# A change to a kernel

A Trainium2 kernel in raw Bass. Each change is traced through the code before it is run; then its result is given, and at the end why.

## The inputs

From the reference program:

~~~python
kernel_name = 'mk_decoder_postln_d1_seqx_r4_70ca60'
~~~

The reference program's inputs, by name, type and shape:

~~~text
x: float32 [64, 256, 256]
ctx_1024: float32 [64, 77, 256]
L0_attn_Wq: float32 [256, 256]
L0_attn_bq: float32 [256]
L0_attn_Wk: float32 [256, 256]
L0_attn_bk: float32 [256]
L0_attn_Wv: float32 [256, 256]
L0_attn_bv: float32 [256]
L0_attn_Wp: float32 [256, 256]
L0_attn_bp: float32 [256]
L0_ffn_weight: float32 [256, 256]
~~~

## The kernel

This version passes the check below. Parts that the changes do not touch are left out, as marked.

~~~python
from contextlib import ExitStack
import concourse.bass as bass
from concourse import mybir
F32 = mybir.dt.float32
F32R = mybir.dt.float32r
BF16 = mybir.dt.bfloat16
ALU = mybir.AluOpType
ACT = mybir.ActivationFunctionType
AX = mybir.AxisListType
P = 128
HEADS = 16
DH = 16
QUADS = 4
# ... lines 14 to 22 stand in the diff
    B, S, E = x.shape
    C = ctx_in.shape[1]
    NP = B // PB
    T = S // P
    KT = PB * T
    EC = E // P
    TOK = PB * S
    CP = 80
    SCALE = float(DH) ** -0.5
    assert (T, EC, KT, TOK, HEADS * DH) == (2, 2, 4, 512, E) and 6 * QUADS == SLOTS and NP >= 5
# ... lines 33 to 35 left out
    with ExitStack() as ctx:
        def sb(name, shape, dt=F32):
            return ctx.enter_context(nc.sbuf_tensor(name, shape, dt))
        def bank(name):
            return ctx.enter_context(nc.psum_tensor(name, [P, 512], F32))
        class Signal:
            def __init__(self, name, per, step=1):
                self.sem = ctx.enter_context(nc.semaphore(name))
                self.per, self.step = per, step
            def value(self, pair, k):
                return pair * (self.per * self.step) + k * self.step
        def need(eng, signal, pair, k):
            v = signal.value(pair, k)
            if isinstance(v, int) and v <= 0:
                return
            eng.wait_ge(signal.sem, v)
        def need_apart(eng, signal, pair, k):
            v = signal.value(pair, k)
            if isinstance(v, int):
                return need(eng, signal, pair, k)
            v = eng.to_reg(v)
            eng.wait_ge(cst, CONSTANTS)
            eng.wait_ge(signal.sem, v)
        ps_av, ps_head = bank("ps_av"), bank("ps_head")
        ps_tail, ps_max, ps_st = ([bank(f"{n}{i}") for i in range(2)] for n in ("ps_tail", "ps_max", "ps_st"))
        ident = sb("ident", [P, P])
        ident_b = sb("ident_b", [P, P], BF16)
        causal_b = sb("causal_b", [P, 4, P], BF16)
# ... lines 64 to 66 left out
        zeros = sb("zeros", [P, PB * T * 4])
# ... lines 68 to 71 left out
        bqk = sb("bqk", [P, 2, EC])
        bv_col = sb("bv_col", [P, EC])
        bv_bc = sb("bv_bc", [P, EC, P])
        bp_row = sb("bp_row", [1, E])
        bias_bc = sb("bias_bc", [P, E])
        wf_abs = sb("wf_abs", [P, 1])
        fscale = sb("fscale", [P, 1])
        wf_half = sb("wf_half", [P, 2])
# ... lines 80 to 93 stand in the diff
        ctxT = sb("ctxT", [P, PB * EC, CP])
        y_sb = sb("y_sb", [P, QUADS, PB, S])
        rden = sb("rden", [P, KT, HEADS])
        yn = sb("yn", [P, KT, E])
        ynT_hi = sb("ynT_hi", [P, EC, TOK], F32R)
        ynT_lo = sb("ynT_lo", [P, EC, TOK], F32R)
# ... lines 100 to 107 left out
        h1T = sb("h1T", [P, EC, TOK])
# ... lines 109 to 113 left out
        p2T = sb("p2T", [C, TOK])
        h2 = sb("h2", [P, KT, E])
        h2T_hi = sb("h2T_hi", [P, EC, TOK], F32R)
        h2T_lo = sb("h2T_lo", [P, EC, TOK], F32R)
        o_sb = sb("o_sb", [P, KT, E])
        wf_q, wf_n = h1[:, 0:EC, :], h1[:, EC:2 * EC, :]
        W_IN = 16 * 9
        w_in = Signal("w_in", 1, W_IN)
        x_in = Signal("x_in", 1, 16)
# ... lines 123 to 129 stand in the diff
        mm_max, mm_st, mm_av = Signal("mm_max", SLOTS), Signal("mm_st", SLOTS), Signal("mm_av", 8)
        mm_y, mm_ynT, mm_proj = Signal("mm_y", 4), Signal("mm_ynT", 2), Signal("mm_proj", 2)
        mm_h1T, mm_sc, mm_pT = Signal("mm_h1T", 2), Signal("mm_sc", 1), Signal("mm_pT", 1)
        mm_xav, mm_h2T, mm_ffn = Signal("mm_xav", 2), Signal("mm_h2T", 2), Signal("mm_ffn", 2)
        xT_hi_ok, qk_hi_ok, v_ok = Signal("xT_hi_ok", 2), Signal("qk_hi_ok", 4), Signal("v_ok", 2)
# ... lines 135 to 154 stand in the diff
        block = ctx.enter_context(nc.Block())
        def run(eng, iteration):
            iteration(-1, load=True, head=True)
            iteration(0, load=True, head=True, main=True)
            iteration(1, load=True, head=True, main=True, tail=True)
            iteration(2, load=True, head=True, main=True, tail=True, late=True)
            with eng.Fori(3, NP - 2) as p:
                iteration(p, load=True, head=True, main=True, tail=True, late=True)
            iteration(NP - 2, head=True, main=True, tail=True, late=True)
            iteration(NP - 1, main=True, tail=True, late=True)
            iteration(NP, tail=True, late=True)
            iteration(NP + 1, late=True)
        def max_unit(p, s, main, head):
            if s + LEAD < SLOTS:
# ... lines 169 to 183 stand in the diff
        PROJ_SLOT, PROJ_READ_SLOT = {12: 0, 13: 1}, {12: 0, 13: 1}
        CTXT_SLOT, CTXT_READ_SLOT = 13, 13.5
        STATS_SLOT, POW_SLOT = {13.5: 0, 22: 1, 28.5: 2}, {14: 0, 24: 1, 29: 2}
        NORM_SLOT = {14: (0, 0), 15: (0, 1), 24.5: (1, 0), 25: (1, 1), 30.5: (2, 0), 36.5: (2, 1)}
        H1T_SLOT, H1T_READ_SLOT = 16.5, 16.5
        SCORE_SLOT, SCORE_MAX_SLOT, SOFTMAX_SLOT = 18, 18, 19.5
        PT_SLOT, PT_READ_SLOT, RSUM_SLOT = 20, 20.5, 21
        XAV_SLOT, XAV_READ_SLOT = 22, {22: (0, 1)}
        H2T_SLOT, H2T_HI_SLOT, H2T_LO_SLOT = 26.5, 26.5, 26.5
        FFN_SLOT, FFN_READ_SLOT = {28: 0, 28.5: 1}, {28: 0, 28.5: 1}
# ... lines 194 to 201 stand in the diff
            for i, w in enumerate((wq, wk, wv, wp, wf)):
                sp.dma_start(w_raw[:, i], w.rearrange("(c p) e -> p c e", p=P)).then_inc(w_in.sem, 16)
            with nc.allow_non_contiguous_dma(reason="biases by partition"):
                for i, b in enumerate((bq, bk)):
# ... lines 206 to 221 stand in the diff
                        need_apart(sp, mm_xT, p + 1, 2)
                        sp.dma_start(xt[:, :, :], x_tiles[:, bass.ds((p + 2) * KT, KT), :])\
                            .then_inc(x_in.sem, 16)
                    if s == RES_SLOT and tail:
                        need_apart(sp, z_ok, p - 2, 2)
                        sp.dma_start(xres[:, :, :], x_tiles[:, bass.ds((p - 1) * KT, KT), :])\
                            .then_inc(xres_in.sem, 16)
                        need_apart(sp, mm_xav, p - 2, 2)
                        sp.dma_start(ctx_sb[:, :, :], ctx_rows[:, bass.ds((p - 1) * PB, PB), :])\
                            .then_inc(ctx_landed.sem, 16)
# ... lines 232 to 239 stand in the diff
                        if q < 3 and head:
                            copy_stack(q, i, p + 1)
                    for pair, a in stages(p, s, tail, late):
                        if a == STORE_SLOT:
                            for b in range(PB):
                                need_apart(sp, norm_ok, pair, 5 + b)
                                sp.dma_start(out_tiles[:, bass.ds(pair * KT + T * b, T), :],
                                             o_sb[:, T * b:T * b + T, :]).then_inc(out_done[b].sem, 16)
            run(sp, iteration)
            for b in range(PB):
                sp.wait_ge(out_done[b].sem, 16 * NP)
        @block.gpsimd
        def _(pool):
            pool.memset(ident[:, :], 0.0).then_inc(cst, 1)
            pool.memset(ident_b[:, :], 0.0).then_inc(cst, 1)
            pool.memset(causal_b[:, :, :], 0.0).then_inc(cst, 1)
# ... lines 256 to 258 left out
            pool.memset(zeros[:, :], 0.0).then_inc(cst, 1)
            pool.wait_ge(cst, 7)
            for m in (ident, ident_b):
                pool.affine_select(out=m[:, :], in_=m[:, :], compare_op=ALU.not_equal, fill=1.0, base=0,
                                   pattern=[[-1, P]], channel_multiplier=1).then_inc(cst, 1)
            pool.affine_select(out=causal_b[:, :, :], in_=causal_b[:, :, :], compare_op=ALU.is_ge, fill=NEG,
                               base=0, pattern=[[0, 4], [-1, P]], channel_multiplier=1).then_inc(cst, 1)
            for b in range(PB):
                for t in range(T):
                    k = T * b + t
                    pool.affine_select(out=xmask[:, k, :], in_=xmask[:, k, :], compare_op=ALU.is_ge,
                                       fill=-1.0e9, base=P * t, pattern=[[-1, C]],
                                       channel_multiplier=1).then_inc(cst, 1)
# ... lines 272 to 280 stand in the diff
                                           pattern=[[0, n], [1, P]], channel_multiplier=-1)\
                            .then_inc(sel_ok.sem, 1)
                    unit = max_unit(p, s, main, head)
# ... lines 284 to 295 stand in the diff
                    if s == BIAS_SLOT and tail:
                        need(pool, xres_in, p - 1, 1)
                        if isinstance(p, int) and p == 1:
                            pool.wait_ge(prep_lo, 5)
# ... lines 300 to 312 stand in the diff
                            need(pool, var_ok, pair, ln + 1)
                            pool.tensor_tensor(out=rstd[:, :], in0=vareps[:, :], in1=neg_half[:, :],
                                               op=ALU.pow).then_inc(rstd_ok.sem, 1)
                            need(pool, rstd_ok, pair, ln + 1)
                            pool.tensor_tensor(out=shift[:, :], in0=negmean[:, :], in1=rstd[:, :],
                                               op=ALU.mult).then_inc(shift_ok.sem, 1)
            run(pool, iteration)
        @block.scalar
        def _(act):
            for i in range(5):
                act.wait_ge(prep_mm, i + 2)
                dst = wfT if i == 4 else wT_hi[i]
                act.activation(dst[:, :, :].rearrange("p c e -> p (c e)"), ps_tail[0][:, :] if i % 2 else ps_head[:, :],
                               ACT.Copy).then_inc(prep_hi, 1)
            def normalize(pair, ln, b, dst):
                need(act, shift_ok, pair, ln + 1)
                for k in (T * b, T * b + 1):
                    last = act.activation(dst[:, k, :], zs[ln % 2][:, k, :], ACT.Identity, bias=shift[:, k:k + 1],
                                          scale=rstd[:, k:k + 1])
                last.then_inc(norm_ok.sem, 1)
            def after_attention(pair, a):
# ... lines 334 to 338 left out
                if a == YNT_HI_SLOT:
                    for c in range(EC):
                        need(act, mm_ynT, pair, c + 1)
                        act.activation(ynT_hi[:, c, :], ps_tail[c][:, :], ACT.Copy).then_inc(ynT_hi_ok.sem, 1)
                if a == CTXT_READ_SLOT:
                    need(act, mm_ctxT, pair, 1)
                    act.activation(ctxT[:, :, 0:C],
                                   ps_tail[0][:, 0:PB * EC * CP].rearrange("p (n c) -> p n c", c=CP)[:, :, 0:C],
                                   ACT.Copy).then_inc(ctxT_ok.sem, 1)
                if a == H1T_READ_SLOT:
                    for c in range(EC):
                        need(act, mm_h1T, pair, c + 1)
                        act.activation(h1T[:, c, :], ps_tail[c][:, :], ACT.Copy).then_inc(h1T_ok.sem, 1)
# ... lines 352 to 358 left out
                if a == PT_READ_SLOT:
                    need(act, mm_pT, pair, 1)
                    act.activation(p2T[:, :], ps_tail[1][0:C, :], ACT.Copy).then_inc(p2T_ok.sem, 1)
                if a == H2T_HI_SLOT:
                    for c in range(EC):
                        need(act, mm_h2T, pair, c + 1)
                        act.activation(h2T_hi[:, c, :], ps_tail[c][:, :], ACT.Copy).then_inc(h2T_hi_ok.sem, 1)
            def iteration(p, load=False, head=False, main=False, tail=False, late=False):
                for s in range(SLOTS):
                    if main:
                        q = s // 6
                        need(act, mm_st, p, s + 1)
                        need(act, mm_av, p, 2 * q - 2)
                        act.activation(probs[:, q % 2, s % 6, :], ps_st[s % 2][:, :], ACT.Exp,
                                       scale=SCALE).then_inc(exp_ok.sem, 1)
                    yq = {8: 0, 14: 1, 20: 2, 2: 3}.get(s)
                    if yq is not None and (tail if yq == 3 else main):
# ... lines 376 to 378 left out
                        act.activation(y_sb[:, yq, :, :].rearrange("p b s -> p (b s)"), ps_av[:, :],
                                       ACT.Copy).then_inc(y_ok.sem, 1)
                    if s in MT_SLOT and (main if MT_SLOT[s] else head):
                        q, pair = MT_SLOT[s], p + (MT_SLOT[s] == 0)
                        need(act, mm_mT, pair, q + 1)
                        need(act, mrow_in[(q - 1) % 4], pair - (q == 0), 1)
# ... lines 385 to 396 stand in the diff
                            c = XT_HI_SLOT[t]
                            need(act, mm_xT, p + 1, c + 1)
                            act.activation(xT_hi[:, c, :], ps_head[:, :], ACT.Copy).then_inc(xT_hi_ok.sem, 1)
                        if t in QK_HI_SLOT and head:
                            c, i = QK_HI_SLOT[t]
                            n = 2 * c + i + 1
# ... lines 403 to 409 stand in the diff
                            need(act, mm_v, p, b + 1)
                            need(act, mm_av, p - 1, 7 + b)
                            act.activation(v_ext[:, T * b:T * b + T, :, 0:DH].rearrange("p t h d -> p (t h) d"),
                                           ps_head[:, :].rearrange("p (n d) -> p n d", d=DH),
                                           ACT.Copy).then_inc(v_ok.sem, 1)
            run(act, iteration)
        @block.vector
        def _(dve):
            steps = [0]
            def step(ins):
# ... lines 420 to 427 stand in the diff
            dve.wait_ge(w_in.sem, W_IN)
            step(dve.tensor_reduce(wf_abs[:, :], w_raw[:, 4], axis=AX.XY, op=ALU.add,
                                   apply_absolute_value=True))
            dve.wait_ge(prep_mm, 1)
            step(dve.tensor_scalar(fscale[:, :], ps_av[:, 0:1], 1.0 / (E * E), EPS, ALU.mult, ALU.max))
            for i, half in enumerate((0.5, -0.5)):
# ... lines 434 to 436 left out
            step(dve.tensor_tensor(out=wf_q, in0=wf_q, in1=wf_n, op=ALU.subtract))
            for c in range(EC):
                step(dve.tensor_scalar(bv_bc[:, c, :], ones[:, :], bv_col[:, c:c + 1], None, ALU.mult))
            for i in range(4):
                dve.wait_ge(prep_hi, i + 1)
                dve.tensor_tensor(out=wT_lo[i][:, :, :].rearrange("p c e -> p (c e)"),
                                  in0=ps_tail[0][:, :] if i % 2 else ps_head[:, :],
                                  in1=wT_hi[i][:, :, :].rearrange("p c e -> p (c e)").bitcast(F32),
                                  op=ALU.subtract).then_inc(prep_lo, 1)
            dve.wait_ge(prep_mm, 7)
            dve.tensor_copy(bias_bc[:, :], ps_av[:, 0:E]).then_inc(prep_lo, 1)
            def statistics(pair, ln):
                for b in range(PB):
                    need(dve, z_ok, pair, 2 * ln + 1 + b)
                    for k in (T * b, T * b + 1):
                        last = dve.bn_stats(bnst[:, k, :], zs[ln % 2][:, k, :])
                last.then_inc(stats_ok.sem, 1)
                need_apart(dve, stats_ok, pair, ln + 1)
# ... lines 455 to 458 left out
                dve.tensor_scalar(vareps[:, :], mv[:, :, 1], EPS, None, ALU.add)
                dve.tensor_scalar(negmean[:, :], mv[:, :, 0], -1.0, None, ALU.mult).then_inc(var_ok.sem, 1)
            def after_attention(pair, a):
                if a == H2T_LO_SLOT:
                    for c in range(EC):
                        need(dve, h2T_hi_ok, pair, c + 1)
                        dve.tensor_tensor(out=h2T_lo[:, c, :], in0=ps_tail[c][:, :],
                                          in1=h2T_hi[:, c, :].bitcast(F32), op=ALU.subtract)\
                            .then_inc(h2T_lo_ok.sem, 1)
                if a in FFN_READ_SLOT:
                    b = FFN_READ_SLOT[a]
                    need(dve, mm_ffn, pair, b + 1)
                    for k in (T * b, T * b + 1):
                        last = dve.scalar_tensor_tensor(
                            out=zs[0][:, k, :], in0=ps_tail[b][:, (k % T) * E:(k % T + 1) * E],
                            scalar=fscale[:, 0:1], in1=h2[:, k, :], op0=ALU.mult, op1=ALU.add)
                    last.then_inc(z_ok.sem, 1)
                if a in DIVIDE_SLOT:
                    for k in DIVIDE_SLOT[a]:
                        need(dve, mm_y, pair, k + 1)
                        y3 = ps_tail[k % 2][:, :].rearrange("p (h d) -> p h d", d=HW)
                        dve.reciprocal(rden[:, k, :].unsqueeze(2), y3[:, :, DH:DH + 1])\
                            .then_inc(rden_ok.sem, 1)
                        need(dve, rden_ok, pair, k + 1)
                        dve.tensor_tensor(out=yn[:, k, :].rearrange("p (h d) -> p h d", d=DH),
                                          in0=y3[:, :, 0:DH],
                                          in1=rden[:, k, :].unsqueeze(2).to_broadcast([P, HEADS, DH]),
                                          op=ALU.mult).then_inc(yn_ok.sem, 1)
                if a == YNT_LO_SLOT:
                    for c in range(EC):
                        need(dve, ynT_hi_ok, pair, c + 1)
                        dve.tensor_tensor(out=ynT_lo[:, c, :], in0=ps_tail[c][:, :],
                                          in1=ynT_hi[:, c, :].bitcast(F32), op=ALU.subtract)\
                            .then_inc(ynT_lo_ok.sem, 1)
                if a in PROJ_READ_SLOT:
                    b = PROJ_READ_SLOT[a]
                    need(dve, mm_proj, pair, b + 1)
                    need(dve, xres_ok, pair, 1)
                    need(dve, norm_ok, pair - 1, 6)
                    dve.tensor_tensor(out=zs[0][:, T * b:T * b + T, :].rearrange("p t e -> p (t e)"),
                                      in0=ps_tail[b][:, :],
                                      in1=xres[:, T * b:T * b + T, :].rearrange("p t e -> p (t e)"),
                                      op=ALU.add).then_inc(z_ok.sem, 1)
                if a == SCORE_MAX_SLOT:
                    need(dve, mm_sc, pair, 1)
                    dve.tensor_tensor(out=sc[:, :, :],
                                      in0=ps_tail[0][:, 0:KT * CP].rearrange("p (k c) -> p k c", c=CP)[:, :, 0:C],
                                      in1=xmask[:, :, :], op=ALU.add).then_inc(sc_ok.sem, 1)
                    need(dve, sc_ok, pair, 1)
                    dve.tensor_reduce(nmx[:, :], sc[:, :, :], axis=AX.X, op=ALU.max, negate=True)\
# ... lines 509 to 512 left out
                if a in XAV_READ_SLOT:
                    need(dve, rsum_ok, pair, 1)
                    for b in XAV_READ_SLOT[a]:
                        need(dve, mm_xav, pair, b + 1)
                        for k in (T * b, T * b + 1):
                            last = dve.scalar_tensor_tensor(
                                out=zs[1][:, k, :], in0=ps_tail[b][:, (k % T) * E:(k % T + 1) * E],
                                scalar=rsum[:, k:k + 1], in1=h1[:, k, :], op0=ALU.mult, op1=ALU.add)
                        last.then_inc(z_ok.sem, 1)
                if a in STATS_SLOT:
                    statistics(pair, STATS_SLOT[a])
            def iteration(p, load=False, head=False, main=False, tail=False, late=False):
                for s in range(SLOTS):
# ... lines 526 to 543 stand in the diff
                        if t in XT_LO_SLOT and head:
                            c = XT_LO_SLOT[t]
                            need(dve, xT_hi_ok, p + 1, c + 1)
# ... lines 547 to 563 stand in the diff
            def three_passes(dst, st_hi, st_lo, mv_hi, mv_lo, chunks):
                n = 0
                for c in range(chunks):
                    for a, m in ((st_hi, mv_hi), (st_hi, mv_lo), (st_lo, mv_hi)):
                        last = pe.matmul(dst, a(c), m(c), start=(n == 0), stop=(n == 3 * chunks - 1))
                        n += 1
                return last
            pe.wait_ge(cst, 9)
            pe.wait_ge(vcst, 4)
            pe.matmul(ps_av[:, 0:1], ones[:, :], wf_abs[:, :], start=True, stop=True).then_inc(prep_mm, 1)
            pe.wait_ge(w_in.sem, W_IN)
            def transpose_weights(i, src):
                dst = ps_tail[0] if i % 2 else ps_head
# ... lines 577 to 585 left out
            pe.wait_ge(vcst, 12)
            pe.wait_ge(prep_lo, 4)
            transpose_weights(4, wf_q)
            n = 0
            for c in range(EC):
                for part in (wT_hi[3], wT_lo[3]):
                    pe.matmul(ps_av[:, 0:E], bv_bc[:, c, :], part[:, c, :].bitcast(F32), start=(n == 0), stop=False)
                    n += 1
# ... lines 594 to 599 stand in the diff
                    need(pe, h2T_lo_ok, pair, 2)
                    for t in range(T):
                        tok = slice((T * b + t) * P, (T * b + t + 1) * P)
                        n = 0
                        for c in range(EC):
                            for part in (h2T_hi, h2T_lo):
# ... lines 606 to 609 left out
                if a in HEADS_SLOT:
                    for k in HEADS_SLOT[a]:
                        b, t = k // T, k % T
# ... lines 613 to 618 left out
                        for q in range(QUADS):
# ... lines 620 to 629 left out
                if a in PROJ_SLOT:
                    b = PROJ_SLOT[a]
                    need(pe, ynT_lo_ok, pair, 2)
                    for t in range(T):
                        tok = slice((T * b + t) * P, (T * b + t + 1) * P)
# ... lines 635 to 638 left out
                if a == CTXT_SLOT:
                    need(pe, ctx_landed, pair, 1)
                    need(pe, z_ok, pair, 1)
                    for b in range(PB):
# ... lines 643 to 655 left out
                if a == SCORE_SLOT:
                    need(pe, h1T_ok, pair, 2)
                    for k in range(KT):
                        for c in range(EC):
                            last = pe.matmul(ps_tail[0][:, k * CP:k * CP + C], h1T[:, c, k * P:(k + 1) * P],
                                             ctxT[:, (k // T) * EC + c, 0:C], start=(c == 0), stop=(c == EC - 1))
# ... lines 662 to 667 left out
                if a == XAV_SLOT:
                    need(pe, p2T_ok, pair, 1)
                    for b in range(PB):
                        for t in range(T):
                            k = T * b + t
                            last = pe.matmul(ps_tail[b][:, t * E:(t + 1) * E], p2T[:, k * P:(k + 1) * P],
                                             ctx_sb[:, b, :], start=True, stop=True)
                        last.then_inc(mm_xav.sem, 1)
                if a == H2T_SLOT:
                    need(pe, norm_ok, pair, 4)
                    for c in range(EC):
                        for k in range(KT):
# ... lines 680 to 740 stand in the diff
                                                 tile_position=(0, HW * j))
                        last.then_inc(mm_av.sem, 1)
                    if s in MT_SLOT and (main if MT_SLOT[s] else head):
                        q, pair = MT_SLOT[s], p + (MT_SLOT[s] == 0)
                        need(pe, negmax_ok, pair, q + 1)
                        need(pe, y_ok, pair, q - 1)
                        for b in range(PB):
# ... lines 748 to 754 stand in the diff
                            after_attention(pair, a)
                        if t in XT_SLOT and head:
                            c = XT_SLOT[t]
                            if c == 0:
                                need(pe, x_in, p + 1, 1)
                                need(pe, v_ok, p, 2)
                            else:
                                need(pe, xT_lo_ok, p + 1, 1)
                            for k in range(KT):
                                last = pe.transpose(ps_head[:, k * P:(k + 1) * P], xt[:, k, c * P:(c + 1) * P],
                                                    ident[:, :])
                            last.then_inc(mm_xT.sem, 1)
                        if t in QK_SLOT and head:
                            c, i = QK_SLOT[t]
                            n = 2 * c + i + 1
# ... lines 770 to 776 stand in the diff
                                         lambda k: xT_hi[:, k, :], lambda k: xT_lo[:, k, :], EC)\
                                .then_inc(mm_qk.sem, 1)
# ... lines 779 to 785 stand in the diff
                                tok = slice((T * b + tile) * P, (T * b + tile + 1) * P)
                                last = three_passes(ps_head[:, tile * E:(tile + 1) * E],
                                                    lambda c: xT_hi[:, c, tok], lambda c: xT_lo[:, c, tok],
                                                    lambda c: wT_hi[2][:, c, :], lambda c: wT_lo[2][:, c, :], EC)
                            last.then_inc(mm_v.sem, 1)
# ... lines 791 to 809 left out
~~~

## The check

Each version is built for the chip and then run in the instruction-level simulator with its race detector on. The run must end, and the outputs must be finite and agree with the reference within bounds. A version can fail by a data race, a semaphore race, a deadlock, NaN or inf, wrong values, a read of memory that it has not written, or a refusal by the build. The simulator fills memory that was never written with NaN and refuses most reads of bytes that still belong to an earlier tile.

## Change 1, to the kernel above

~~~diff
--- before.py
+++ after.py
@@ -14,9 +14,11 @@
 PB = 2
 SLOTS = 24
 HW = 32
-NPARTS = 6
+NPARTS = 3
 KROWS = NPARTS * DH
-LEAD = 10
+HALF = P // 2
+PAIRS_H = HEADS // 2
+LEAD = 11
 NEG = -1.0e30
 EPS = 1e-5
 def decoder_layer(nc, x, ctx_in, wq, bq, wk, bk, wv, bv, wp, bp, wf, out):
@@ -80,14 +82,13 @@
         xt = sb("xt", [P, KT, E])
         xT_hi = sb("xT_hi", [P, EC, TOK], F32R)
         xT_lo = sb("xT_lo", [P, EC, TOK], F32R)
-        parts = [sb(f"parts{i}", [P, EC, NPARTS, TOK], BF16) for i in range(2)]
-        rest = sb("rest", [P, 2, TOK])
-        stack = [sb(f"stack{i}", [P, HEADS, TOK], BF16) for i in range(2)]
+        parts = [sb(f"parts{i}", [P, EC, NPARTS, TOK], F32R) for i in range(2)]
+        stack = [sb(f"stack{i}", [P, PAIRS_H, TOK]) for i in range(2)]
+        ones_t = sb("ones_t", [P, TOK])
         v_ext = sb("v_ext", [P, KT, HEADS, HW])
-        rowmax = sb("rowmax", [P, 2, PB, T, 4])
-        rowmax2 = sb("rowmax2", [P, 2, PB, 4])
-        negmax = sb("negmax", [P, PB, T, 2, 4], BF16)
-        negmax_t = sb("negmax_t", [8, TOK], BF16)
+        rowmax = sb("rowmax", [P, 2, PB, T, 2, 2])
+        negmax = sb("negmax", [P, PB, T, 2, 2, 2], BF16)
+        negmax_t = sb("negmax_t", [8, TOK])
         probs = sb("probs", [P, 2, 6, 512])
         xres = sb("xres", [P, KT, E])
         ctx_sb = sb("ctx_sb", [C, PB, E])
@@ -123,7 +124,7 @@
         xres_in = Signal("xres_in", 1, 16)
         ctx_landed = Signal("ctx_landed", 1, 16)
         stack_in = [[Signal(f"{n}_stack_in{q}", 4, 16) for n in "qk"] for q in range(QUADS)]
-        mrow_in = [Signal(f"mrow_in{q}", 1, 16) for q in range(QUADS)]
+        mrow_in = [Signal(f"mrow_in{q}", 2, 16) for q in range(QUADS)]
         out_done = [Signal(f"out_done{b}", 1, 16) for b in range(PB)]
         mm_xT, mm_qk, mm_v = Signal("mm_xT", 2), Signal("mm_qk", 4), Signal("mm_v", 2)
         mm_mT, mm_ctxT = Signal("mm_mT", 4), Signal("mm_ctxT", 1)
@@ -135,20 +136,21 @@
         ctxT_ok, exp_ok, y_ok = Signal("ctxT_ok", 1), Signal("exp_ok", SLOTS), Signal("y_ok", 4)
         ynT_hi_ok, h1T_ok = Signal("ynT_hi_ok", 2), Signal("h1T_ok", 2)
         p2_ok, p2T_ok, h2T_hi_ok = Signal("p2_ok", 1), Signal("p2T_ok", 1), Signal("h2T_hi_ok", 2)
-        mid_ok, mT_ok = Signal("mid_ok", 4), Signal("mT_ok", 4)
-        xT_lo_ok, rest_ok, copies_ok = Signal("xT_lo_ok", 2), Signal("rest_ok", 4), Signal("copies_ok", 4)
-        max_ok, max2_ok = Signal("max_ok", SLOTS), Signal("max2_ok", 4)
+        mT_ok = Signal("mT_ok", 4)
+        xT_lo_ok, qk_lo_ok = Signal("xT_lo_ok", 2), Signal("qk_lo_ok", 4)
+        max_ok = Signal("max_ok", SLOTS)
         rden_ok, yn_ok, ynT_lo_ok = Signal("rden_ok", 4), Signal("yn_ok", 4), Signal("ynT_lo_ok", 2)
         z_ok, stats_ok, mv_ok = Signal("z_ok", 6), Signal("stats_ok", 3), Signal("mv_ok", 3)
         var_ok, norm_ok = Signal("var_ok", 3), Signal("norm_ok", 6)
         sc_ok, nmx_ok, rsum_ok = Signal("sc_ok", 1), Signal("nmx_ok", 1), Signal("rsum_ok", 1)
         h2T_lo_ok = Signal("h2T_lo_ok", 2)
         neghi_ok, negmax_ok = Signal("neghi_ok", 4), Signal("negmax_ok", 4)
-        sel_ok, low_ok, xres_ok = Signal("sel_ok", SLOTS), Signal("low_ok", 4), Signal("xres_ok", 1)
+        sel_ok, dup_ok, xres_ok = Signal("sel_ok", SLOTS), Signal("dup_ok", 4), Signal("xres_ok", 1)
         rstd_ok, shift_ok = Signal("rstd_ok", 3), Signal("shift_ok", 3)
         cst = ctx.enter_context(nc.semaphore("cst"))
         CONSTANTS = 10 + KT
         vcst = ctx.enter_context(nc.semaphore("vcst"))
+        ones_in = ctx.enter_context(nc.semaphore("ones_in"))
         prep_mm = ctx.enter_context(nc.semaphore("prep_mm"))
         prep_hi = ctx.enter_context(nc.semaphore("prep_hi"))
         prep_lo = ctx.enter_context(nc.semaphore("prep_lo"))
@@ -169,15 +171,14 @@
                 return (p, s + LEAD) if main else None
             return (p + 1, s + LEAD - SLOTS) if head else None
         MT_SLOT = {21: 0, 3: 1, 9: 2, 15: 3}
-        STACK_SLOT = {0: ((3, 1),), 3: ((3, 0),), 9: ((0, 0),), 11: ((0, 1),),
-                      14: ((1, 0),), 16: ((1, 1),), 19: ((2, 0),), 21: ((2, 1),)}
+        STACK_SLOT = {0: ((3, 1),), 2: ((3, 0),), 8: ((0, 0),), 10: ((0, 1),),
+                      13: ((1, 0),), 14: ((1, 1),), 19: ((2, 0),), 20: ((2, 1),)}
         X_SLOT, RES_SLOT, BIAS_SLOT = 4, 2, 3
         XT_SLOT, XT_HI_SLOT, XT_LO_SLOT = {3: 0, 4: 1}, {3.5: 0, 4: 1}, {3.5: 0, 4: 1}
         QK_SLOT = {5: (0, 0), 7.5: (0, 1), 14.5: (1, 0), 16: (1, 1)}
         QK_HI_SLOT = {5: (0, 0), 7.5: (0, 1), 14.5: (1, 0), 16: (1, 1)}
-        QK_REST_SLOT = {5.5: (0, 0), 8: (0, 1), 14.5: (1, 0), 16.5: (1, 1)}
-        QK_MID_SLOT = {6.5: (0, 0), 8.5: (0, 1), 16: (1, 0), 18.5: (1, 1)}
-        QK_LOW_SLOT = {7: (0, 0), 10: (0, 1), 17: (1, 0), 20: (1, 1)}
+        QK_LO_SLOT = {5.5: (0, 0), 8: (0, 1), 14.5: (1, 0), 16.5: (1, 1)}
+        QK_DUP_SLOT = {6: (0, 0), 8: (0, 1), 15: (1, 0), 17: (1, 1)}
         V_SLOT, V_READ_SLOT = {0: 0, 1.5: 1}, {0: 0, 2.5: 1}
         HEADS_SLOT, DIVIDE_SLOT = {6: (0, 1), 8: (2, 3)}, {6.5: (0, 1), 8.5: (2, 3)}
         YNT_SLOT, YNT_HI_SLOT, YNT_LO_SLOT = 10.5, 10.5, 10.5
@@ -194,8 +195,12 @@
         STORE_SLOT = 39
         def stages(p, s, tail, late):
             return [(p - 2, s + SLOTS)] * late + [(p - 1, s)] * tail
-        HI, HI_COPIES = (0, 2), (slice(1, 3), slice(3, 5))
-        MID, MIDS, LOW = (3, 0), (slice(3, 6, 2), slice(0, 6, 5)), (4, 1)
+        HI, DUP, LO = 0, (1, 2), (2, 1)
+        def scores_unit(n):
+            v = n % 6
+            return n // 6, v, v % 2
+        def rows(r, n):
+            return slice(HALF * r, HALF * r + n)
         @block.sync
         def _(sp):
             sp.dma_start(xt[:, :, :], x_tiles[:, 0:KT, :]).then_inc(x_in.sem, 16)
@@ -206,16 +211,20 @@
                     sp.dma_start(bqk[:, i, :], b.rearrange("(c p) -> p c", p=P)).then_inc(w_in.sem, 16)
                 sp.dma_start(bv_col[:, :], bv.rearrange("(c p) -> p c", p=P)).then_inc(w_in.sem, 16)
             sp.dma_start(bp_row[:, :], bp.rearrange("(a e) -> a e", a=1)).then_inc(w_in.sem, 16)
+            sp.wait_ge(vcst, 1)
+            for r in range(2):
+                sp.dma_start(stack[1][HALF * r + KROWS:HALF * r + KROWS + 2, :, :],
+                             ones_t[0:2 * PAIRS_H, :]).then_inc(ones_in, 16)
             def copy_stack(q, i, pair):
                 c = q // 2
-                need_apart(sp, copies_ok, pair, 2 * c + i + 1)
-                need_apart(sp, low_ok, pair, 2 * c + i + 1)
+                need_apart(sp, qk_lo_ok, pair, 2 * c + i + 1)
+                need_apart(sp, dup_ok, pair, 2 * c + i + 1)
                 need_apart(sp, mm_st, pair - 1, 6 * q + 6)
                 for j in range(4):
                     h = 4 * q + j
-                    r = h % 8
-                    sp.dma_start(stack[i][0:KROWS, h, :], parts[i][DH * r:DH * r + DH, c, :, :])\
-                        .then_inc(stack_in[q][i].sem, 16)
+                    at = DH * (h % 8)
+                    sp.dma_start(stack[i][rows(h % 2, KROWS), h // 2, :],
+                                 parts[i][at:at + DH, c, :, :].bitcast(F32)).then_inc(stack_in[q][i].sem, 16)
             def iteration(p, load=False, head=False, main=False, tail=False, late=False):
                 for s in range(SLOTS):
                     if s == X_SLOT and load:
@@ -232,8 +241,9 @@
                     if s in MT_SLOT and (main if MT_SLOT[s] else head):
                         q, pair = MT_SLOT[s], p + (MT_SLOT[s] == 0)
                         need_apart(sp, mT_ok, pair, q + 1)
-                        sp.dma_start(stack[0][KROWS:KROWS + 2, 4 * q:4 * q + 4, :], negmax_t[:, :])\
-                            .then_inc(mrow_in[q].sem, 16)
+                        for r in range(2):
+                            sp.dma_start(stack[0][HALF * r + KROWS:HALF * r + KROWS + 2, 2 * q:2 * q + 2, :],
+                                         negmax_t[4 * r:4 * r + 4, :]).then_inc(mrow_in[q].sem, 16)
                     for q, i in STACK_SLOT.get(s, ()):
                         if q == 3 and main:
                             copy_stack(q, i, p)
@@ -272,9 +282,9 @@
             def iteration(p, load=False, head=False, main=False, tail=False, late=False):
                 for s in range(SLOTS):
                     if main:
-                        q, u = s // 6, s % 3
-                        buf = probs[:, q % 2, s % 6, :]
-                        n, w = (4, P) if u == 2 else (2, S)
+                        q, v, _ = scores_unit(s)
+                        buf = probs[:, q % 2, v, :]
+                        n, w = (4, P) if v >= 4 else (2, S)
                         part = buf.rearrange("p (j c) -> p j c", c=w)[:, :, 0:P]
                         need_apart(pool, exp_ok, p, s + 1)
                         pool.affine_select(out=part, in_=part, compare_op=ALU.is_ge, fill=0.0, base=0,
@@ -284,12 +294,11 @@
                     if unit and unit[1] % 6 == 5:
                         pair, n = unit
                         q = n // 6
-                        m = rowmax[:, q % 2]
-                        need(pool, max2_ok, pair, q + 1)
+                        need(pool, max_ok, pair, n + 1)
                         need(pool, mm_mT, pair, q)
-                        mx = m.rearrange("p b t j -> p (b t) j")
-                        hi, lo = (negmax[:, :, :, i, :].rearrange("p b t j -> p (b t) j") for i in range(2))
-                        pool.tensor_tensor(out=hi, in0=mx, in1=zeros[:, :].rearrange("p (k j) -> p k j", j=4),
+                        mx = rowmax[:, q % 2].rearrange("p b t r j -> p (b t) r j")
+                        hi, lo = (negmax[:, :, :, :, i, :].rearrange("p b t r j -> p (b t) r j") for i in range(2))
+                        pool.tensor_tensor(out=hi, in0=mx, in1=zeros[:, :].rearrange("p (k r j) -> p k r j", r=2, j=2),
                                            op=ALU.add).then_inc(neghi_ok.sem, 1)
                         need(pool, neghi_ok, pair, q + 1)
                         pool.tensor_tensor(out=lo, in0=mx, in1=hi, op=ALU.subtract).then_inc(negmax_ok.sem, 1)
@@ -300,13 +309,11 @@
                         pool.tensor_tensor(out=xres[:, :, :], in0=xres[:, :, :],
                                            in1=bias_bc[:, :].unsqueeze(1).to_broadcast([P, KT, E]),
                                            op=ALU.add).then_inc(xres_ok.sem, 1)
-                    if s in QK_LOW_SLOT and head:
-                        c, i = QK_LOW_SLOT[s]
-                        n = 2 * c + i + 1
-                        need(pool, mid_ok, p + 1, n)
-                        pool.tensor_tensor(out=parts[i][:, c, LOW[i], :], in0=rest[:, i, :],
-                                           in1=parts[i][:, c, MID[i], :], op=ALU.subtract)\
-                            .then_inc(low_ok.sem, 1)
+                    if s in QK_DUP_SLOT and head:
+                        c, i = QK_DUP_SLOT[s]
+                        need_apart(pool, qk_hi_ok, p + 1, 2 * c + i + 1)
+                        pool.tensor_copy(parts[i][:, c, DUP[i], :], parts[i][:, c, HI, :].bitcast(F32))\
+                            .then_inc(dup_ok.sem, 1)
                     for pair, a in stages(p, s, tail, late):
                         if a in POW_SLOT:
                             ln = POW_SLOT[a]
@@ -385,12 +392,6 @@
                         act.activation(negmax_t[:, :], ps_av[:, :].bitcast(BF16)[0:8, 0:TOK], ACT.Copy)\
                             .then_inc(mT_ok.sem, 1)
                     for t in (s, s + 0.5):
-                        if t in QK_MID_SLOT and head:
-                            c, i = QK_MID_SLOT[t]
-                            n = 2 * c + i + 1
-                            need(act, rest_ok, p + 1, n)
-                            act.activation(parts[i][:, c, MIDS[i], :], rest[:, i:i + 1, :].to_broadcast([P, 2, TOK]),
-                                           ACT.Copy).then_inc(mid_ok.sem, 1)
                         for pair, a in stages(p, t, tail, late):
                             after_attention(pair, a)
                         if t in XT_HI_SLOT and head:
@@ -403,7 +404,7 @@
                             need(act, mm_qk, p + 1, n)
                             for q in (2 * c, 2 * c + 1):
                                 need(act, stack_in[q][i], p, 4)
-                            act.activation(parts[i][:, c, HI[i], :], ps_head[:, :], ACT.Identity,
+                            act.activation(parts[i][:, c, HI, :], ps_head[:, :], ACT.Identity,
                                            bias=bqk[:, i, c:c + 1]).then_inc(qk_hi_ok.sem, 1)
                         if t in V_READ_SLOT and main:
                             b = V_READ_SLOT[t]
@@ -420,8 +421,8 @@
                 steps[0] += 1
                 ins.then_inc(vcst, 1)
                 dve.wait_ge(vcst, steps[0])
+            dve.memset(ones_t[:, :], 1.0).then_inc(vcst, 1)
             dve.memset(v_ext[:, :, :, :], 0.0).then_inc(vcst, 1)
-            dve.memset(stack[1][KROWS:KROWS + 2, :, :], 1.0).then_inc(vcst, 1)
             steps[0] = 2
             dve.wait_ge(vcst, 2)
             step(dve.memset(v_ext[:, :, :, DH:DH + 1], 1.0))
@@ -526,18 +527,18 @@
                     unit = max_unit(p, s, main, head)
                     if unit:
                         pair, n = unit
-                        q, b, u = n // 6, n // 3 % 2, n % 3
+                        q, v, r = scores_unit(n)
                         need(dve, mm_max, pair, n + 1)
                         if n % 6 == 0:
                             need(dve, negmax_ok, pair, q - 1)
-                        dve.tensor_reduce(rowmax2[:, q % 2, b, :] if u == 2 else rowmax[:, q % 2, b, u, :],
-                                          ps_max[n % 2][:, :].rearrange("p (j c) -> p j c", c=P),
-                                          axis=AX.X, op=ALU.max, negate=True).then_inc(max_ok.sem, 1)
-                        if n % 6 == 5:
-                            need(dve, max_ok, pair, n + 1)
-                            m = rowmax[:, q % 2, :, 1, :]
-                            dve.tensor_tensor(out=m, in0=m, in1=rowmax2[:, q % 2], op=ALU.min)\
-                                .then_inc(max2_ok.sem, 1)
+                        if v < 4:
+                            dve.tensor_reduce(rowmax[:, q % 2, v // 2, 1, r, :],
+                                              ps_max[n % 2][:, :].rearrange("p (j c) -> p j c", c=S),
+                                              axis=AX.X, op=ALU.max, negate=True).then_inc(max_ok.sem, 1)
+                        else:
+                            dve.tensor_reduce(rowmax[:, q % 2, :, 0, r, :],
+                                              ps_max[n % 2][:, :].rearrange("p (b j c) -> p b j c", j=2, c=P),
+                                              axis=AX.X, op=ALU.max, negate=True).then_inc(max_ok.sem, 1)
                     for t in (s, s + 0.5):
                         for pair, a in stages(p, t, tail, late):
                             after_attention(pair, a)
@@ -547,17 +548,13 @@
                             dve.tensor_tensor(out=xT_lo[:, c, :], in0=ps_head[:, :],
                                               in1=xT_hi[:, c, :].bitcast(F32), op=ALU.subtract)\
                                 .then_inc(xT_lo_ok.sem, 1)
-                        if t in QK_REST_SLOT and head:
-                            c, i = QK_REST_SLOT[t]
-                            n = 2 * c + i + 1
-                            need(dve, qk_hi_ok, p + 1, n)
-                            need(dve, low_ok, p + 1, n - 2)
-                            dve.scalar_tensor_tensor(out=rest[:, i, :], in0=ps_head[:, :], scalar=bqk[:, i, c:c + 1],
-                                                     in1=parts[i][:, c, HI[i], :], op0=ALU.add, op1=ALU.subtract)\
-                                .then_inc(rest_ok.sem, 1)
-                            dve.tensor_copy(parts[i][:, c, HI_COPIES[i], :],
-                                            parts[i][:, c, HI[i]:HI[i] + 1, :].to_broadcast([P, 2, TOK]))\
-                                .then_inc(copies_ok.sem, 1)
+                        if t in QK_LO_SLOT and head:
+                            c, i = QK_LO_SLOT[t]
+                            need(dve, qk_hi_ok, p + 1, 2 * c + i + 1)
+                            dve.scalar_tensor_tensor(out=parts[i][:, c, LO[i], :], in0=ps_head[:, :],
+                                                     scalar=bqk[:, i, c:c + 1],
+                                                     in1=parts[i][:, c, HI, :].bitcast(F32),
+                                                     op0=ALU.add, op1=ALU.subtract).then_inc(qk_lo_ok.sem, 1)
             run(dve, iteration)
         @block.tensor
         def _(pe):
@@ -594,6 +591,7 @@
             pe.matmul(ps_av[:, 0:E], ones[0:1, :], bp_row[:, :], start=False, stop=True).then_inc(prep_mm, 1)
             pe.wait_ge(prep_hi, 5)
             pe.wait_ge(prep_lo, 5)
+            pe.wait_ge(ones_in, 32)
             def after_attention(pair, a):
                 if a in FFN_SLOT:
                     b = FFN_SLOT[a]
@@ -680,61 +678,77 @@
                             last = pe.transpose(ps_tail[c][:, k * P:(k + 1) * P], h2[:, k, c * P:(c + 1) * P],
                                                 ident[:, :])
                         last.then_inc(mm_h2T.sem, 1)
+            def pieces(n):
+                return 2 if n % 6 < 4 else 4
+            def block(n, k, wide):
+                q, v, r = scores_unit(n)
+                b, j = (v // 2, k) if v < 4 else (k // 2, k % 2)
+                return 2 * q + j, S * b, slice(S * k, S * k + S) if v < 4 else slice(P * k, P * k + P)
+            def scores_piece(n, k):
+                _, v, r = scores_unit(n)
+                g, t0, at = block(n, k, v < 4)
+                keys = slice(t0, t0 + P) if v < 4 else slice(t0 + P, t0 + S)
+                queries = slice(t0, t0 + S) if v < 4 else slice(t0 + P, t0 + S)
+                return pe.matmul(ps_st[n % 2][:, at], stack[1][rows(r, KROWS + 2), g, keys].bitcast(F32R),
+                                 stack[0][rows(r, KROWS + 2), g, queries].bitcast(F32R), start=True, stop=True)
+            def mask_max(n):
+                bank = ps_max[n % 2][:, :]
+                if n % 6 < 4:
+                    pe.matmul(bank.rearrange("p (j c) -> p j c", c=S)[:, :, P:S], ident_b[:, :], causal_b[:, 0:2, :],
+                              start=True, stop=False, skip_group_check=True)
+                else:
+                    pe.matmul(bank, ident_b[:, :], causal_b[:, :, :].rearrange("p j c -> p (j c)"),
+                              start=True, stop=False, skip_group_check=True)
+            def max_piece(n, k):
+                _, v, r = scores_unit(n)
+                g, t0, at = block(n, k, v < 4)
+                queries = slice(t0 + P, t0 + S) if v < 4 else slice(t0, t0 + P)
+                keys = slice(t0, t0 + S) if v < 4 else slice(t0, t0 + P)
+                bank = ps_max[n % 2]
+                return pe.matmul(bank[:, at], stack[0][rows(r, KROWS), g, queries].bitcast(F32R),
+                                 stack[1][rows(r, KROWS), g, keys].bitcast(F32R), start=False, stop=True,
+                                 skip_group_check=True)
             def iteration(p, load=False, head=False, main=False, tail=False, late=False):
                 for s in range(SLOTS):
+                    unit = max_unit(p, s, main, head)
                     if main:
-                        q, b, u = s // 6, s // 3 % 2, s % 3
                         if s % 6 == 0:
-                            need(pe, mrow_in[q], p, 1)
+                            need(pe, mrow_in[s // 6], p, 2)
                         need(pe, exp_ok, p, s - 1)
-                        t0 = b * S
-                        for j in (range(4) if u == 2 else range(2 * u, 2 * u + 2)):
-                            h = 4 * q + j
-                            if u == 2:
-                                keys, queries, at = slice(t0 + P, t0 + S), slice(t0 + P, t0 + S), P * j
-                            else:
-                                keys, queries, at = slice(t0, t0 + P), slice(t0, t0 + S), S * (j % 2)
-                            last = pe.matmul(ps_st[s % 2][:, at:at + queries.stop - queries.start],
-                                             stack[1][0:KROWS + 2, h, keys], stack[0][0:KROWS + 2, h, queries],
-                                             start=True, stop=True)
-                        last.then_inc(mm_st.sem, 1)
-                    unit = max_unit(p, s, main, head)
                     if unit:
-                        pair, n = unit
-                        q, b, u = n // 6, n // 3 % 2, n % 3
-                        if n % 6 == 0:
+                        if unit[1] % 6 == 0:
                             for i in range(2):
-                                need(pe, stack_in[q][i], pair, 4)
-                        need(pe, max_ok, pair, n - 1)
-                        t0 = b * S
-                        queries = slice(t0, t0 + P) if u == 0 else slice(t0 + P, t0 + S)
-                        keys = slice(t0 + P, t0 + S) if u == 2 else slice(t0, t0 + P)
-                        if u != 1:
-                            pe.matmul(ps_max[n % 2][:, :], ident_b[:, :],
-                                      causal_b[:, :, :].rearrange("p j c -> p (j c)"), start=True, stop=False)
-                        for j in range(4):
-                            h = 4 * q + j
-                            last = pe.matmul(ps_max[n % 2][:, P * j:P * j + P], stack[0][0:KROWS, h, queries],
-                                             stack[1][0:KROWS, h, keys], start=(u == 1), stop=(u == 1 or j == 3))
-                        last.then_inc(mm_max.sem, 1)
-                    av = {5: (0, 0), 8: (0, 1), 11: (1, 0), 14: (1, 1), 17: (2, 0), 20: (2, 1), 23: (3, 0),
+                                need(pe, stack_in[unit[1] // 6][i], unit[0], 4)
+                        need(pe, max_ok, unit[0], unit[1] - 1)
+                        mask_max(unit[1])
+                    for k in range(4):
+                        if main and k < pieces(s):
+                            last = scores_piece(s, k)
+                            if k == pieces(s) - 1:
+                                last.then_inc(mm_st.sem, 1)
+                        if unit and k < pieces(unit[1]):
+                            last = max_piece(unit[1], k)
+                            if k == pieces(unit[1]) - 1:
+                                last.then_inc(mm_max.sem, 1)
+                    av = {7: (0, 0), 8: (0, 1), 13: (1, 0), 14: (1, 1), 19: (2, 0), 20: (2, 1), 1: (3, 0),
                           2: (3, 1)}.get(s)
-                    if av and (tail if s == 2 else main):
+                    if av and (tail if s <= 2 else main):
                         q, b = av
-                        pair = p - (s == 2)
-                        need(pe, sel_ok, pair, 6 * q + 3 * b + 3)
+                        pair = p - (s <= 2)
+                        need(pe, sel_ok, pair, 6 * q + 6)
                         if q == 0:
                             need(pe, v_ok, pair, b + 1)
                         if b == 0:
                             need(pe, y_ok, pair, q)
-                            if q < 3 or head:
+                            if q < 3 or main:
                                 need(pe, mT_ok, pair, q + 2)
                         for kb in range(T):
                             for j in range(4):
                                 if kb == 0:
-                                    pr = probs[:, q % 2, 3 * b + j // 2, S * (j % 2):S * (j % 2) + S]
+                                    pr = probs[:, q % 2, 2 * b + j % 2, S * (j // 2):S * (j // 2) + S]
                                 else:
-                                    pr = probs[:, q % 2, 3 * b + 2, P * j:P * j + P]
+                                    at = P * (2 * b + j // 2)
+                                    pr = probs[:, q % 2, 4 + j % 2, at:at + P]
                                 last = pe.matmul(ps_av[HW * j:HW * j + HW, b * S + kb * P:b * S + S],
                                                  v_ext[:, T * b + kb, 4 * q + j, :], pr,
                                                  start=(kb == 0), stop=(kb == 1), skip_group_check=True,
@@ -748,7 +762,7 @@
                             for t in range(T):
                                 at = (T * b + t) * P
                                 last = pe.transpose(ps_av[:, :].bitcast(BF16)[0:8, at:at + P],
-                                                    negmax[:, b, t, :, :].rearrange("p i j -> p (i j)"), ident_b[:, :])
+                                                    negmax[:, b, t].rearrange("p r i j -> p (r i j)"), ident_b[:, :])
                         last.then_inc(mm_mT.sem, 1)
                     for t in (s, s + 0.5):
                         for pair, a in stages(p, t, tail, late):
@@ -770,7 +784,7 @@
                             if n == 1:
                                 need(pe, xT_lo_ok, p + 1, 2)
                             else:
-                                need(pe, rest_ok, p + 1, n - 1)
+                                need(pe, qk_lo_ok, p + 1, n - 1)
                             out_c = slice(c * P, (c + 1) * P)
                             three_passes(ps_head[:, :],
                                          lambda k: wT_hi[i][:, k, out_c], lambda k: wT_lo[i][:, k, out_c],
@@ -779,7 +793,7 @@
                         if t in V_SLOT and main:
                             b = V_SLOT[t]
                             if b == 0:
-                                need(pe, rest_ok, p, 4)
+                                need(pe, qk_lo_ok, p, 4)
                             else:
                                 need(pe, v_ok, p, 1)
                             for tile in range(T):
~~~

### Trace

1. The hunks in order.
 - Constants: `NPARTS` 6→3, so `KROWS` = 48; `HALF` = 64, `PAIRS_H` = 8, `LEAD` 10→11.
 - SBUF: `parts` F32R, `stack` [128,8,512] F32, `ones_t` new, `rest` and `rowmax2` gone, `rowmax` and `negmax` reshaped, `negmax_t` F32.
 - Semaphores: `mrow_in` has `per` 2. `qk_lo_ok`, `dup_ok` and `ones_in` are new; `mid_ok`, `rest_ok`, `copies_ok`, `low_ok` and `max2_ok` go.
 - Slot tables: `STACK_SLOT`, `QK_LO_SLOT`, `QK_DUP_SLOT`. Helpers `scores_unit` and `rows`.
 - sync: ones DMAs, `copy_stack`, two mrow DMAs.
 - gpsimd: mask geometry, negmax views, dup copy.
 - scalar: mid copies removed, HI index changed.
 - vector: memsets, rowmax reductions, lo part.
 - tensor: interleaved scores and max pieces on half-array rows, new `av` slots, transpose view, waits renamed.

2. Space. `parts` stays 2·3·512·4 = 12288 B per tile and `stack` stays 8·512·4 = 16384 B. `rest` frees 4096 B; `ones_t` adds 2048 B and `negmax_t` adds 1024 B. The total shrinks.

3. Ones rows. `ones_t` is the first DVE memset and gives vcst 1. SP waits for 1, then sends `ones_t[0:16, :]` (8192 elements) to [2,8,512] (8192 elements), twice. PE waits `ones_in` 32, the full count of both. The second memset on vcst follows on DVE's in-order queue. `steps[0] = 2` still counts two memsets, so PE's waits on 4 and 12 keep their meaning.

4. Parts layout. A source [16,3,512] goes to rows 3d+part of a 48-row half. For q the parts are hi, hi, lo (`DUP[0]`=1, `LO[0]`=2). For k they are hi, lo, hi (`DUP[1]`=2, `LO[1]`=1). The products are hi·hi, hi·lo and lo·hi, which is right. Head h sits in half h%2, group h//2. Rows 50..63 of each half are never written, and the matmuls read 50 or 48 rows only.

5. Who orders writes to `parts`? ACT waits `stack_in[q][i]` of pair p at 4 for both quads of c before it writes HI. DVE's LO and Pool's DUP wait `qk_hi_ok`, so both inherit that order. The copy waits `qk_lo_ok` and `dup_ok` at 2c+i+1. Pool slots 6, 8, 15, 17 keep the order n = 1..4. PE reuses `ps_head` after `qk_lo_ok` n-1, and DVE's read follows ACT's, so both readers are finished.

6. Mrow. The transposed row is 4r+2i+j. DMA r sends rows 4r..4r+3 to rows 64r+48+i, group 2q+j, meaning head 4q+2j+r. That agrees with `copy_stack`. PE waits `need(pe, mrow_in[s // 6], p, 2)` = 32p+32.

7. The ACT line `need(act, mrow_in[(q - 1) % 4], pair - (q == 0), 1)` is unchanged, yet `per` is now 2. It waits for 32·pair+16, half the count. Can ACT overwrite `negmax_t` while the other DMA reads it? The DMA notes in the Trainium skill say two DMAs sharing a semaphore can fill a partial count between them, so this wait alone proves nothing.
 Other order exists. For q=1 at ACT slot 3, ACT has already passed `need(act, mm_st, p, s + 1)`, i.e. unit 4. PE issued those scores after its slot-0 wait on `mrow_in[0]` at the full count. q=2 at slot 9 follows PE's slot-6 wait on `mrow_in[1]`; q=3 at slot 15 follows slot 12; q=0 of p+1 at slot 21 follows slot 18 on `mrow_in[3]`. In iteration -1 only q=0 of pair 0 runs, with no predecessor. Both DMAs are therefore complete before the weak wait, and all their increments are ordered before it. Neither a data race nor an ambiguous wait follows.

8. Scores geometry. For v<4, b=v//2, r=v%2 and piece k is head 2k+r at column 256k. For v≥4, b=k//2 and j=k%2 at column 128k. AV reads `2*b + j%2` at S·(j//2), and `4 + j%2` at P·(2b+j//2). They agree. Pool's mask uses (2,S) and (4,P) in the same split.

9. Max geometry. For v<4 the queries are the second 128 and the keys all 256; the mask covers columns P:S of each half. Its `start=True` clears the bank's bits, so by the PSUM rules of the Trainium skill the pieces overwrite columns 0:P and add on P:S. For v≥4 the mask covers the whole bank. DVE reduces to [P,2] for t=1 and [P,b,j] for t=0. All of `rowmax[q%2]` is written over six units before Pool's `max_ok` n+1. Pool's view merges b (stride 4r·… down to t) evenly in both tensors, and `zeros` has 16 columns = 4·2·2.

10. Row tiles. Rows start at 0 or 64, with K = 50 or 48. Different row tiles of one tiling mode must not write one bank and quadrant together. `ps_st[n % 2]` is always used with r = n%2, and likewise `ps_max[n % 2]`. Since 11 is odd, scores and max in one slot use opposite halves and separate tensors. The full-height mask shares rows with its max pieces. Both operands of each piece start on the same partition.

11. Correction to step 9: in `rowmax`, b has stride 8 and t stride 4; in `negmax`, b has 16 and t 8. Both merge as (b t), leaving three free dims.

12. Max timing. Quad q ends at slots 18, 0, 6, 12; the transposes are at 21, 3, 9, 15. Pool waits `mm_mT` for the previous quad: at slot 0, that of slot 21; at 6, slot 3. Max n=0 at slot 13 needs copies of slots 8 and 10; n=6 at 19 needs 13 and 14; n=12 at slot 1 needs 19 and 20; n=18 at 7 needs 0 and 2. Copy waits on `mm_st` 6q+6 are met at PE slots 5, 11, 17 and 23, all earlier. No cycle appears through SP's order.

13. AV timing. Quads run at (7,8), (13,14), (19,20), (1,2), with `sel_ok` 6q+6 from pool slots 5, 11, 17, 23. `mT_ok` q+2 comes from 3, 9, 15, 21, so `ps_av` is drained first. Transposes at 9, 15, 21, 3 wait for y reads at 8, 14, 20, 2. For q=3 the guard is now `main`: in iteration p it waits 4(p-1)+5 = 4p+1, given by pair p's first transpose; at iteration NP it is skipped.

14. Does moving AV (3,0) from 23 to slot 1 deadlock with V? ACT at slot 0 waits `mm_av` (p-1, 7), now made at PE slot 1. PE slot 1 needs `exp_ok` (p,0), `y_ok` 3 (slot 20), `mT_ok` (slot 21), pool slot 23, `stack_in[2]` (SP slot 20) and `max_ok` from DVE slot 23. None needs ACT past slot 0. PE's V b=1, at 1.5, waits `v_ok` 1 after that AV. The wait is later, not circular. `probs` buffer 1 is rewritten only at slot 6 behind `mm_av` (p,0), after slot 2.

15. Types. DMA sides are both F32 through `bitcast(F32)`, so no cast is asked of SP. Matmul operands are both F32R bitcasts holding rounded values, ones, or bf16-exact maxima. `def block` is local to the PE function; the decorators use the outer name. Whether the builder objects to F32R views of F32 tiles is not something the Trainium skill says.

16. Weighing. No failure was found. The riskiest access is ACT's rewrite of `negmax_t` behind a half-count wait; it is closed by `need(act, mm_st, p, s + 1)` together with PE's `need(pe, mrow_in[s // 6], p, 2)`. Remaining doubt lies in the F32R operands and the row-tile position left to the builder. The forecast is a pass.

Verdict before the run: it passes the check (chance of passing: 77 in 100).

### Result

The version passed the check. It also gave the right result on a Trainium2 chip.

## Why change 1 passed

A near version failed with a semaphore race:

~~~text
SemaphoreRace: The program ends on core 0 but no engine of the core is ordered after these semaphore increments. Wait for each on core 0 before the program ends (a plain Pool drain also waits for Pool's own DMAs):
  semaphore $171 ones_in: SP (I-63) (incremented it to 16), SP (I-64) (incremented it to 32)
~~~

From that version to this one:

~~~diff
--- before.py
+++ after.py
@@ -592,4 +592,5 @@
             pe.wait_ge(prep_hi, 5)
             pe.wait_ge(prep_lo, 5)
+            pe.wait_ge(ones_in, 32)
             def after_attention(pair, a):
                 if a in FFN_SLOT:
@@ -705,10 +706,4 @@
                 keys = slice(t0, t0 + S) if v < 4 else slice(t0, t0 + P)
                 bank = ps_max[n % 2]
-                if v < 4:
-                    return split_max(bank, at, r, g, queries, keys)
-                return pe.matmul(bank[:, at], stack[0][rows(r, KROWS), g, queries].bitcast(F32R),
-                                 stack[1][rows(r, KROWS), g, keys].bitcast(F32R), start=False, stop=True,
-                                 skip_group_check=True)
-            def split_max(bank, at, r, g, queries, keys):
                 return pe.matmul(bank[:, at], stack[0][rows(r, KROWS), g, queries].bitcast(F32R),
                                  stack[1][rows(r, KROWS), g, keys].bitcast(F32R), start=False, stop=True,
~~~

The easiest place to break is the new constant path. Before the change the ones rows of `stack[1]` were rows 96–97, filled by a DVE memset covered by `vcst`. Now they are rows 48–49 of each half, and SP copies them from `ones_t` with two DMAs, each adding 16 to `ones_in`. Every scores piece reads these rows through `rows(r, KROWS + 2)`. The line `pe.wait_ge(ones_in, 32)` stands before PE's main loop and takes both full increments.

The near version differs in that wait. It also had `split_max`, which returned the same matmul as the other branch, so its removal is inert. The message names `ones_in`, "incremented it to 16" and "incremented it to 32", with no engine ordered after either before the program ends. Its rule, from the message: each of these DMA increments must be waited for on the core before the end. The DMA skill page gives the data side: only the full count shows that the data landed.

The message names no pair of PE's reads of the ones rows and the DMA writes.

The half-count wait on `mrow_in` is protected by PE's full wait `need(pe, mrow_in[s // 6], p, 2)`, which ACT inherits through `mm_st`.

The trace in hindsight. The forecast was right. Step 3 decided the place the near version broke: it counted two DMAs of 8192 elements and PE's wait for 32. It used that wait for the data only and did not mention that it also consumes the increments before the program ends. Step 7 closed the other real risk, the half-count `mrow_in` wait, by PE's full wait at slots 0, 6, 12 and 18.

Step 9's loose stride wording was already put right in step 11: 8 and 4 in `rowmax`, 16 and 8 in `negmax`.

Step 15 left open whether the builder takes F32R views of F32 tiles, and step 16 the row-tile position left to it; the build and the right result on the chip settle both for this kernel.

To carry over. When a constant filled by an engine memset is instead filled by DMAs on a new semaphore, count their increments and find an engine that waits for the full sum before the first reader and so before the program ends.
